# A change to a kernel

A Trainium2 kernel in Tile. Each change is traced through the code before it is run; then its result is given, and at the end why.

## The inputs

From the reference program:

~~~python
kernel_name = 'mk_seq_preln_d2_jaxref_r8_b7c2e4'
~~~

The reference program's inputs, by name, type and shape:

~~~text
L0_attn_x: float32 [8, 1024, 128]
L0_attn_Wq: float32 [256, 128]
L0_attn_Wkv_down: float32 [64, 128]
L0_attn_Wk_up: float32 [256, 64]
L0_attn_Wv_up: float32 [256, 64]
L0_attn_Wo: float32 [128, 256]
L0_ffn_gate_w: float32 [14, 128]
L0_ffn_w1: float32 [14, 128, 256]
L0_ffn_b1: float32 [14, 256]
L0_ffn_w2: float32 [14, 256, 128]
L0_ffn_b2: float32 [14, 128]
L1_attn_Wq: float32 [128, 128]
L1_attn_Wk: float32 [128, 128]
L1_attn_Wv: float32 [128, 128]
L1_attn_Wo: float32 [128, 128]
L1_ffn_router_w: float32 [8, 128]
L1_ffn_W1: float32 [8, 128, 512]
L1_ffn_b1: float32 [8, 512]
L1_ffn_W2: float32 [8, 512, 128]
L1_ffn_b2: float32 [8, 128]
~~~

## The kernel

This version passes the check below. Parts that the changes do not touch are left out, as marked.

~~~python
from contextlib import ExitStack
from types import SimpleNamespace
import concourse.bass as bass
import concourse.tile as tile
from concourse import mybir
from concourse._compat import with_exitstack
F32 = mybir.dt.float32
BF16 = mybir.dt.bfloat16
U32 = mybir.dt.uint32
AF = mybir.ActivationFunctionType
ALU = mybir.AluOpType
AX = mybir.AxisListType
PSUM = bass.MemoryType.PSUM
P = 128
NB = 8
T = 1024
D = 128
CPB = T // P
NCHUNK = NB * CPB
# ... lines 20 to 23 left out
E0, F0 = 14, 256
K0 = F0 // P
CAP0 = NB * T
TW0 = 256
TI0 = TW0 // P
NT0 = 2 * NB * T // TW0 + E0 - 1
SOONER = 6
NT0_SOON = (2 * SOONER * T - E0 * (TW0 - 1)) // TW0
NT0_REST = NT0 - NT0_SOON
NT0_MAIN = 72 - NT0_SOON
REG0 = TW0 + CAP0
ROWS0 = E0 * REG0 + TW0
# ... lines 36 to 39 left out
SUB = 64
LOW = 3e38
PAIR = 2
NPAIR = NCHUNK // PAIR
FEPS = 1e-6
E1, F1 = 8, 512
K1 = F1 // P
CAP1 = 1280
STEPS1 = 29
UNIT = 16
BLK = 512
# ... lines 51 to 57 stand in the diff
L_END = L_B2 + D
C_ID, C_CAUS, C_LOW, C_BD, C_HM, C_I14, C_I8, C_SCAN = 0, 128, 264, 392, 536, 540, 554, 562
C_SEL = 192
C_E0 = 626
C_TW = C_E0 + E0
C_J = C_TW + CAP0 // TW0
C_TOK = C_J + NT0
C_END = C_TOK + NCHUNK
@with_exitstack
def tile_two_layers(
    ctx: ExitStack,
# ... lines 69 to 71 left out
):
    nc = tc.nc
    keep = ctx.enter_context(tc.tile_pool(name="keep", bufs=1))
    stat = ctx.enter_context(tc.tile_pool(name="stat", bufs=2))
    xs = []
    for b in range(NB):
        xb = keep.tile([P, CPB, D], F32, name=f"x{b}", tag=f"x{b}")
# ... lines 79 to 83 left out
    ident = cst[:, C_ID:C_ID + P]
# ... lines 85 to 90 left out
    ones = keep.tile([P, P], F32, name="ones")
# ... lines 92 to 95 left out
    def keep_busy(bank, n):
        for _ in range(n):
            nc.tensor.matmul(
                bank.rearrange("p (a b) -> p a b", a=2), lhsT=ones_b[:, :P],
                rhs=ones_b.unsqueeze(1).to_broadcast([P, 2, 2 * P]), start=True, stop=True,
            )
    last_dve = []
    class Recorded:
        def __getattr__(self, name):
            def issue(*args, **kw):
                ins = getattr(nc.vector, name)(*args, **kw)
# ... lines 107 to 109 left out
    vec = Recorded()
# ... lines 111 to 113 left out
    def filled(tab, name, rest, ne, grid=None):
        per = CAP0 // TW0
        if grid is None:
            grid = tab.tile([P, ne, per], F32, name=f"grid{name}", bufs=1)
        nc.vector.tensor_tensor(
            grid, rest.unsqueeze(2).to_broadcast([P, ne, per]),
            cst[:, C_TW:C_TW + per].unsqueeze(1).to_broadcast([P, ne, per]), ALU.is_gt,
        )
        tiles = tab.tile([P, ne], F32, name=f"tiles{name}")
        nc.vector.tensor_reduce(tiles, grid, AX.X, ALU.add)
        upto = tab.tile([P, ne], F32, name=f"upto{name}")
        nc.vector.tensor_tensor_scan(upto, ones[:, :ne], tiles, 0.0, ALU.mult, ALU.add)
        return tiles, upto
    def leads(tab, name, base, ne):
        lead = tab.tile([P, ne + 1], F32, name=f"lead{name}")
        nc.vector.memset(lead[:, ne:], float(ne * REG0))
        nc.vector.tensor_tensor(lead[:, :ne], base, cst[:, C_E0:C_E0 + ne], ALU.add)
        hop = tab.tile([P, ne], F32, name=f"hop{name}")
        nc.vector.tensor_tensor(hop, lead[:, 1:], lead[:, :ne], ALU.subtract)
        return lead, hop
    def of_tiles(tab, name, lead, hop, upto, ne):
        j = cst[:, C_TOK:C_TOK + 1]
        past, hops = (tab.tile([P, ne], F32, name=f"{name}{which}") for which in ("past", "hops"))
        nc.vector.tensor_scalar(past, upto, j, None, ALU.is_le)
        nc.vector.tensor_tensor(hops, past, hop, ALU.mult)
        both = tab.tile([P, 2], F32, name=f"both{name}")
        nc.vector.tensor_reduce(both[:, 0:1], hops, AX.X, ALU.add)
        nc.vector.scalar_tensor_tensor(both[:, 0:1], j, float(TW0), both[:, 0:1], ALU.mult, ALU.add)
        nc.vector.tensor_scalar(both[:, 0:1], both[:, 0:1], lead[:, 0:1], float(ne * REG0), ALU.add, ALU.min)
        nc.vector.tensor_reduce(both[:, 1:2], past, AX.X, ALU.add)
        nc.vector.tensor_scalar(both[:, 1:2], both[:, 1:2], float(ne - 1), None, ALU.min)
        return both
    def numbered(tab, name, both, ps, nt):
        for i in range(2):
            nc.tensor.transpose(ps[:, i, :], both[:, i:i + 1], ident)
        def copies():
            numbers = [tab.tile([1, nt], mybir.dt.int32, name=f"{name}_j{i}") for i in range(2)]
            for i in range(2):
# ... lines 152 to 170 stand in the diff
            if j not in held:
                n = min(6, nt - j)
                _, values = nc.values_load_multi_w_load_instructions(
                    table[0:1, j:j + n], engines=[engine], min_val=0, max_val=top,
                    skip_runtime_bounds_check_because="the table is clamped where it is made",
                )
                held.update(zip(range(j, j + n), values))
            return held.pop(j)
        return value
    def behind(ins, name, kind=mybir.DependencyClass.NoSync):
        tc.add_manual_dep(
            ins, name, mybir.DependencyInfo(kind, mybir.DependencyReason.DATA), reason="the order of issue"
        )
    layer0 = ctx.enter_context(ExitStack())
    routes = layer0.enter_context(tc.tile_pool(name="routes", bufs=1))
    dram = ctx.enter_context(tc.tile_pool(name="dram", bufs=1, space=bass.MemoryType.DRAM))
    rows_in = dram.tile([ROWS0, D], F32, name="rows_in")
    rows_out = dram.tile([NT0 * TW0, D], F32, name="rows_out")
    shares = routes.tile([P, 2, NB, CPB], F32, name="shares")
    counts = routes.tile([P, E0], F32, name="counts")
    nc.gpsimd.memset(counts, 0.0)
# ... lines 192 to 194 left out
    tab0 = layer0w.enter_context(tc.tile_pool(name="b_tab", bufs=1, side="right"))
    chosen = tab0.tile([P, 2, NB, CPB], F32, name="chosen")
    ranks = tab0.tile([P, 2, NB, CPB], F32, name="ranks")
    def tiles0(blob, tables, work, bank, first, last):
        engines = mybir.EngineType.SP, mybir.EngineType.DVE
        tops = E0 * REG0, E0 - 1
        looks = {}
        def look(j, i):
            soon = j < NT0_SOON
# ... lines 204 to 209 left out
        def fetch(j):
            r = look(j, 0)
            t = work.tile([P, TI0, D], F32, name="xr", bufs=6)
            ins = tc.keep_in_program_order(nc.sync.dma_start(
                out=t, in_=rows_in[bass.ds(r, TW0), :].rearrange("(p i) d -> p i d", i=TI0)
            )).ins
            if j < NT0_SOON:
                tc.declare_no_dep(ins, group="late_rows", reason="whole tiles of earlier rows")
                tc.add_to_no_dep_group("fetched", ins)
            return t
        def stage(j):
            e = look(j, 1)
            t = work.tile([P, 1, B_END], F32, name="wt", bufs=4)
            vec.tensor_copy(t, blob[:, bass.ds(e, 1), :])
            return t[:, 0, :]
        def turn(t):
            ps = bank((P, TI0, P), "px")
            for i in range(TI0):
                nc.tensor.transpose(ps[:, i, :], t[:, i, :], ident)
            xt = work.tile([P, TW0], F32, name="xt", bufs=3)
            nc.scalar.copy(xt, ps.rearrange("p i t -> p (i t)"))
            return xt
# ... lines 232 to 256 left out
        made, ahead = [], [fetch(j) for j in range(first, min(first + 4, last))]
        weights = [stage(j) for j in range(first, first + 2)]
        t = ahead.pop(0)
        ready = [(t, turn(t))]
# ... lines 261 to 276 left out
    with ExitStack() as ph:
        wts = ph.enter_context(tc.tile_pool(name="a_w", bufs=1))
        work = ph.enter_context(tc.tile_pool(name="a_work", bufs=2))
        powers = ph.enter_context(ExitStack())
        exps = [
            powers.enter_context(tc.tile_pool(name=f"a_exps{i}", bufs=n, side="right")) for i, n in enumerate((1, 2, 4))
        ]
        exps[0].tile([P, E0 * B_END - 4 * 4 * BLK], F32, name="room")
        stat0 = ph.enter_context(tc.tile_pool(name="a_stat", bufs=2))
        big = layer0w.enter_context(tc.tile_pool(name="a_big", bufs=7, space=PSUM))
# ... lines 287 to 336 left out
        def bank(shape=(P, BLK), name="big"):
            return big.tile(list(shape), F32, name=name, tag="big")
        class Norm:
            def __init__(self, b, c0, n, xn, xt):
                self.b, self.c0, self.n, self.xn, self.xt = b, c0, n, xn, xt
                self.off = stat0.tile([P, n], F32, name=f"off{n}", bufs=3)
                self.st = stat0.tile([P, n, 6], F32, name=f"bnst{n}", bufs=2)
# ... lines 344 to 448 left out
        nums, dens, tops = {}, {}, []
# ... lines 450 to 467 left out
        def settle(n, qb, late=False):
# ... lines 469 to 474 left out
                turned = work.tile([P, BLK // 32, 32], F32, name="dens", bufs=1)
# ... lines 476 to 478 left out
                s = work.tile([P, BLK // 32, 32], F32, name="dens", bufs=1)
# ... lines 480 to 492 left out
        moving = []
# ... lines 494 to 497 left out
            def __init__(self, b, c0, n):
                self.b, self.c0, self.n = b, c0, n
                self.shape = [P, n, E0]
                self.flat = "p c e -> p (c e)"
                self.copy = nc.scalar.copy if n == CPB else vec.tensor_copy
                self.stat = stat0
                self.kept = {} if not c0 else {
                    name: routes.tile([P, CPK, *rest], F32, name=f"{name}_late")
                    for name, rest in (("pr", (E0,)), ("top2", ()))
                }
# ... lines 508 to 526 left out
            def tile(self, name, shape=None, **kw):
                if self.stat is not stat0:
                    return self.stat.tile(shape or self.shape, F32, name=f"{name}_late", bufs=1)
                return stat0.tile([P, CPB, *(shape or self.shape)[2:]], F32, name=name, **kw)[:, :self.n]
# ... lines 531 to 563 left out
                rest = self.tile("rest", bufs=1)
# ... lines 565 to 582 left out
            def softmax(self):
                self.p1, self.p2 = (self.tile(name, [P, self.n]) for name in ("p1", "p2"))
                vec.tensor_reduce(self.p1, self.ex, AX.X, ALU.add)
                vec.reciprocal(self.p1, self.p1)
                vec.tensor_tensor(self.p2, self.e2, self.p1, ALU.mult)
# ... lines 588 to 596 left out
                self.both = stat0.tile([P, E0, CPB + 1], F32, name="both", bufs=1)
# ... lines 598 to 602 left out
                ahead = stat0.tile([P, E0, CPB + 1], F32, name="ahead", bufs=1)
# ... lines 604 to 637 left out
                to = self.tile("to", [P, n])
# ... lines 639 to 642 left out
                def move(j, spaced):
                    ins = nc.gpsimd.indirect_dma_start(
                        out=rows_in, out_offset=bass.IndirectOffsetOnAxis(ap=at[:, j:j + 1], axis=0),
                        in_=xn[:, c0 + j, :], in_offset=None,
                    )
                    tc.declare_no_dep(ins.ins, group="rows_in", reason="rows are distinct")
                    tc.add_to_no_dep_group("rows_in", ins.ins)
                    if b >= SOONER:
                        tc.declare_no_dep(ins.ins, group="fetched", reason="whole tiles of earlier rows")
                        tc.add_to_no_dep_group("late_rows", ins.ins)
                    tc.keep_in_program_order(ins)
                    if spaced:
                        behind(ins.ins, last_dve[0], mybir.DependencyClass.Sync)
                    last_move[:] = [ins.ins.name]
# ... lines 657 to 712 left out
        def at(h, f, *args):
            todo[h].append(lambda: f(*args))
# ... lines 715 to 759 left out
        def complete(b, h0):
            f, norm = Finish(b, 0, CPB), []
            last = b == NB - 2
# ... lines 763 to 773 left out
            if last:
                steps = (
# ... lines 776 to 793 left out
        def last_half():
            h0, f, norm = 64 * (NB - 1) + 1, Finish(NB - 1, 0, CPK), []
            product(h0 + 46, f.project, 0)
            at(h0 + 47, lambda: norm.append(f.norm()))
            for i in range(2):
                at(h0 + 47, lambda i=i: norm[0].stats(2 * i))
            at(h0 + 47, lambda: norm[0].power()())
            at(h0 + 48, lambda: norm[0].offset())
            for i in range(2):
                at(h0 + 48 + i, lambda i=i: norm[0].scaled(2 * i))
            product(h0 + 50, lambda: norm[0].turned(0))
            product(h0 + 51, f.logits)
            product(h0 + 58, f.rank)
            for h, step in zip((52, 53, 53, 54, 55, 55, 56, 59, 60, 60), (
                f.first, f.exponentials, f.second, f.third, f.fourth, f.exponential2, f.count, f.places, f.softmax,
                f.weights,
            )):
                at(h0 + h, step)
        soon = SimpleNamespace()
        def soon_total():
            ps = bank((P, E0), "tot")
            nc.tensor.matmul(ps, lhsT=ones, rhs=counts, start=True, stop=True)
            def less():
# ... lines 817 to 835 stand in the diff
                soon.numbers = copies()
            return copy
        for f in range(NB):
            frame(f)
# ... lines 840 to 848 stand in the diff
            def both():
                invert()
                at(h + wait, divide())
            at(h + 1, both)
        def summed(h, n, qb, e):
            add_up(n, qb, e, True, True)
            settle_soon(h, n, qb, 5 if h + LEAD + 5 < STEPS else 2)
        SPLIT = 5
        weighing, follow, tie = None, [], []
        h = 0
        for n, qb in blocks:
            for kc in range(CPB):
                for hp in range(2):
                    quiet = h + LEAD >= STEPS
                    if hp == 0:
                        e = exps[1 if h // 2 % 6 > 3 else 2].tile([P, 4, BLK], F32, name="e")
                    ahead = apart.pop(h)
                    if hp == 0 and not quiet:
                        if spreading and h % HALVES == 2 * SPLIT:
                            ahead.append(split)
                        for piece in ahead:
# ... lines 870 to 912 left out
                    if kc % 2 == 1 and hp == 1 and not quiet:
                        if kc == 1:
                            total = exps[0].tile([P, 4, BLK], F32, name="total", bufs=2)
                        for i in range(4):
                            ins = pinned(
# ... lines 918 to 926 left out
                    if hp == 1:
                        weighing = (n, qb, kc, e)
                        if kc % 2 == 0:
                            first = e
# ... lines 931 to 941 left out
        blob = layer0w.enter_context(
            tc.tile_pool(name="blob", bufs=1, side="right", reuse_waits="tile")
# ... lines 944 to 947 left out
        tile_work = tiling.enter_context(
            tc.tile_pool(name="b_work", bufs=2, side="right", reuse_waits="tile")
        )
        by_hand = {mybir.EngineType.PE, mybir.EngineType.DVE, mybir.EngineType.Activation}
        hand.enter_context(tc.manual_schedule(engines=by_hand))
        tables0 = SimpleNamespace(soon=soon.numbers)
        run = tiles0(blob, tables0, tile_work, bank, 0, NT0_SOON + NT0_MAIN)
# ... lines 955 to 970 left out
        def logits():
            f.logits()()
# ... lines 973 to 986 left out
            rest, tables0.base = (tile_work.tile([P, E0], F32, name=f"{name}_rest") for name in ("rest", "base"))
            nc.vector.scalar_tensor_tensor(rest, soon.taken, float(-TW0), ps, ALU.mult, ALU.add)
            _, tables0.upto = filled(tile_work, "_rest", rest, E0)
            nc.vector.scalar_tensor_tensor(tables0.base, tables0.upto, float(-TW0), ps, ALU.mult, ALU.add)
        def rest_leads():
            tables0.lead, tables0.hop = leads(tile_work, "_rest", tables0.base, E0)
        def rest_of_tiles():
            tables0.both = of_tiles(tile_work, "_rest", tables0.lead, tables0.hop, tables0.upto, E0)
# ... lines 995 to 998 left out
        def places():
# ... lines 1000 to 1006 left out
            for b in range(0, NB, 2):
                for k in range(2):
# ... lines 1009 to 1022 left out
                    to, lm, bk = mine
# ... lines 1024 to 1033 left out
        for piece in (
            invert, divided, projected, measured, scaled, lambda: norm.turned(0), logits, chosen_once, chosen_twice, counted, ranked, f.places, rest_total,
            rest_leads, rest_of_tiles, rest_numbered, rest_copied,
        ):
# ... lines 1038 to 1044 left out
    wts1 = ctx.enter_context(tc.tile_pool(name="c_w", bufs=1))
# ... lines 1046 to 1055 left out
    counts1 = keep.tile([P, E1], F32, name="counts1")
    rows1 = dram.tile([ROWS1, RW1], F32, name="rows1")
# ... lines 1058 to 1081 left out
    def warm():
        row = wts1.tile([P, D], F32, name="unread")
# ... lines 1084 to 1091 left out
    for i, _ in enumerate(run):
# ... lines 1093 to 1097 left out
        next(placing, None)
    assert next(placing, None) is None
    hand.close()
    tiling.close()
    crowd0 = nc.values_load(
        over0, min_val=0, max_val=NT0, skip_runtime_bounds_check_because="it is made of counts",
    )
    with tc.If(crowd0 > 0):
        with ExitStack() as ph:
            crowd_work = ph.enter_context(tc.tile_pool(name="f_work", bufs=2, reuse_waits="tile"))
            with tc.manual_schedule(engines=by_hand):
                for _ in tiles0(blob, tables0, crowd_work, bank, NT0_SOON + NT0_MAIN, NT0):
                    pass
    layer0w.close()
    pv = keep.tile([P, E1, NCHUNK], F32, name="pv")
# ... lines 1113 to 1118 stand in the diff
        stat1 = ph.enter_context(tc.tile_pool(name="c_stat", bufs=2))
        pk = ph.enter_context(tc.tile_pool(name="c_pk", bufs=1, space=PSUM))
        pm = ph.enter_context(tc.tile_pool(name="c_pm", bufs=3, space=PSUM))
        ph.enter_context(tc.manual_schedule(
            engines={mybir.EngineType.PE, mybir.EngineType.DVE, mybir.EngineType.Activation}
        ))
        PPB = CPB // PAIR
        TP = PAIR * P
        gots, accs, norms, xns, xTs, qks, qms, kks, ams = ({} for _ in range(9))
        states, oTs, os_, atts, rows, xT2s = ({} for _ in range(6))
        def at_pair(p):
            b, i = divmod(p, PPB)
            return b, slice(PAIR * i, PAIR * i + PAIR)
        def tokens_of(p):
            b, cs = at_pair(p)
            return rows[b][:, cs, D:2 * D]
        def stats(p):
# ... lines 1136 to 1144 left out
            ins = tc.keep_in_program_order(nc.gpsimd.tensor_tensor(rs, ve, mhalf[:, :PAIR], ALU.pow)).ins
# ... lines 1146 to 1168 left out
        def gather(p, i):
# ... lines 1170 to 1172 left out
            for k in range(2):
                ins = tc.keep_in_program_order(nc.gpsimd.indirect_dma_start(
                    out=gots[p][:, i, k, :], out_offset=None, in_=rows_out,
                    in_offset=bass.IndirectOffsetOnAxis(
# ... lines 1177 to 1180 left out
        def weigh1(p):
            b, cs = at_pair(p)
            if p % PPB == 0:
                rows[b] = work.tile([P, CPB, RW1], F32, name="row", bufs=5)
# ... lines 1185 to 1335 left out
        def project_out(p):
            attT = atts.pop(p)
            py = pm.tile([P, PAIR, D], F32, name="py", tag="pm")
# ... lines 1339 to 1354 left out
        moving = []
        class Route:
            def __init__(self, b, c0, n):
                self.b, self.c0, self.n = b, c0, n
                self.shape = [P, n, E1]
            def tile(self, name, shape=None):
                return stat1.tile([P, CPB, *(shape or self.shape)[2:]], F32, name=name, bufs=1)[:, :self.n]
            def logits(self):
                lg = pm.tile(self.shape, F32, name="lg", tag="pm")
                for j in range(self.n):
                    c = self.c0 + j
                    nc.tensor.matmul(
                        lg[:, j, :], lhsT=xT2s[self.b][:, c * P:(c + 1) * P], rhs=router_sb, start=True, stop=True
                    )
                mx = self.tile("mx1", [P, self.n])
                nc.vector.tensor_reduce(mx, lg, AX.X, ALU.max)
                self.pr = self.tile("pr1")
                nc.vector.tensor_tensor(
                    self.pr, lg, mx.unsqueeze(2).to_broadcast(self.shape), ALU.subtract
                )
            def exponentials(self):
                self.ex = self.tile("ex1")
                nc.scalar.activation(self.ex, self.pr, AF.Exp)
            def softmax(self):
                self.top = self.tile("top", [P, self.n])
                nc.vector.tensor_reduce(self.top, self.ex, AX.X, ALU.add)
                nc.vector.reciprocal(self.top, self.top)
# ... lines 1382 to 1389 left out
                self.oh = self.tile("oh")
# ... lines 1391 to 1393 left out
            def count(self):
                n = self.n
                mine, ahead = (stat1.tile([P, E1, CPB + 1], F32, name=name, bufs=1) for name in ("mine", "ahead1"))
                if n < CPB:
                    nc.vector.memset(mine, 0.0)
                nc.vector.tensor_copy(mine[:, :, 0], counts1)
                nc.vector.tensor_copy(mine[:, :, 1:n + 1].rearrange("p e c -> p c e"), self.oh)
                flat = "p e c -> p (e c)"
                nc.vector.tensor_tensor_scan(
                    ahead.rearrange(flat), restart1.rearrange(flat), mine.rearrange(flat), 0.0, ALU.mult, ALU.add
                )
                nc.vector.tensor_copy(counts1, ahead[:, :, CPB])
                self.mine, self.ahead = mine[:, :, 1:n + 1], ahead[:, :, :n]
            def rank(self):
                ps = pm.tile([P, E1, self.n], F32, name="rk", tag="pm")
                flat = "p e c -> p (e c)"
                nc.tensor.matmul(ps.rearrange(flat), lhsT=below, rhs=self.mine, start=True, stop=False)
                nc.tensor.matmul(ps.rearrange(flat), lhsT=ones, rhs=self.ahead, start=False, stop=True)
                self.pick = self.tile("cand1")
                nc.vector.tensor_tensor(self.pick, ps.rearrange("p e c -> p c e"), self.oh, ALU.mult)
            def places(self):
                b, c0, n = self.b, self.c0, self.n
                to = self.tile("to1", [P, n])
                nc.vector.tensor_reduce(to, self.pick, AX.X, ALU.add)
# ... lines 1418 to 1424 stand in the diff
                    pv[:, :, c0:c0 + self.n].rearrange("p e c -> p c e"), self.oh,
# ... lines 1426 to 1438 stand in the diff
            )
            behind(ins, last.name)
            since.append(ins.name)
        def gather_to(n):
            for h in range(gathered[0], min(n, PAIR * NPAIR)):
                gather(*divmod(h, PAIR))
            gathered[0] = max(n, gathered[0])
        def stage(p, f, *args):
            if 0 <= p < NPAIR:
                f(p, *args)
        def scatter(n):
            for _ in range(n):
                if moving:
                    moving.pop(0)()
# ... lines 1453 to 1457 left out
        slots = {}
        def planned(t, r, plan):
            pieces = (
                r.logits, r.choose, r.exponentials, r.count, r.softmax, r.rank, r.places, r.keep_top,
            )
            for f, (n, slot) in zip(pieces, plan):
                slots.setdefault((t + n, slot), []).append(f)
        late_half.stat = stat1
        slots[5, 2] = [late_half.exponentials, late_half.exponential2]
        slots[6, 1] = [late_half.softmax]
        slots[7, 1] = [late_half.weights]
        for b in range(NB - 2):
            planned(PPB * b + PPB + 2, Route(b, 0, CPB), (
                (0, 2), (1, 0), (1, 0), (2, 0), (2, 0), (3, 0), (3, 1), (3, 1),
            ))
# ... lines 1473 to 1478 stand in the diff
        gather_to(4)
        combined(0)
        gather_to(6)
        offset(0)
        front_norm(0)
        front_transposed(0)
        combined(1)
        gather_to(8)
        front_project(0)
        combined(2)
        gather_to(9)
        offset(1)
        front_norm(1)
        front_transposed(1)
        offset(2)
        store_nil(E1)
        for t in range(NPAIR):
            stage(t + 3, weigh1)
            stage(t, keys_values)
# ... lines 1498 to 1503 stand in the diff
            pieces(t, -1)
            gather_to(12 + 2 * t if t > 2 else (10, 13, 16)[t])
            scattered = 1 if 12 + 2 * t < PAIR * NPAIR else 2
            scatter(scattered)
            stage(t + 2, front_transposed)
            stage(t - 2, att_transposed)
            stage(t + 3, combine, 1)
            stage(t, advance, 0, 0)
            stage(t + 3, stats)
            gather_to(13 + 2 * t if t > 2 else (11, 14, 17)[t])
            scatter(scattered)
# ... lines 1515 to 1524 stand in the diff
            stage(t, advance, 1, 0)
            if t == NPAIR - 1:
# ... lines 1527 to 1532 stand in the diff
            elif t < E1 // 2 + E1:
                e = t - E1 // 2
                nc.scalar.dma_start(out=blob_1[:, e, :], in_=blob1[:, e, :])
# ... lines 1536 to 1680 stand in the diff
            ))
@with_exitstack
def dropped(ph, tc, nc, v):
    res = ph.enter_context(tc.tile_pool(name="e_res", bufs=1))
    work = ph.enter_context(tc.tile_pool(name="e_work", bufs=2))
    psum = ph.enter_context(tc.tile_pool(name="e_ps", bufs=2, space=PSUM))
    ones, pv = v.ones, v.pv
    full = [P, E1, NCHUNK]
    thr = res.tile([P, E1], F32, name="thr")
    nc.vector.memset(thr, 0.0)
    cmp = res.tile(full, F32, name="cmp")
    def wide(t):
        return t.unsqueeze(2).to_broadcast(full)
    def count(t):
        n = work.tile([P, E1], F32, name="n")
        nc.vector.tensor_reduce(n, t, AX.X, ALU.add)
        ps = psum.tile([P, E1], F32, name="pc", tag="pc")
        nc.tensor.matmul(ps, lhsT=ones, rhs=n, start=True, stop=True)
# ... lines 1699 to 1707 left out
    above = res.tile(full, F32, name="above")
# ... lines 1709 to 1711 left out
    at = res.tile(full, F32, name="at")
    nc.vector.tensor_tensor(at, pv, wide(thr), ALU.is_equal)
    flat = "p e c -> p (e c)"
    before = psum.tile(full, F32, name="pc", tag="pc")
    nc.tensor.matmul(before.rearrange(flat), lhsT=v.below, rhs=at.rearrange(flat), start=True, stop=True)
# ... lines 1717 to 1732 left out
    to = res.tile([P, NCHUNK], F32, name="to_d")
    nc.vector.scalar_tensor_tensor(to, kept, float(NB * T), v.tok, ALU.mult, ALU.add)
    rows = res.tile([P, NCHUNK], U32, name="rows_d")
    nc.vector.tensor_copy(rows, to)
    w = v.blob_1[:, 0, :]
    for blk in range(NBLK):
        row = work.tile([P, CPK, RW1], F32, name="row")
        for i in range(CPK):
            c = blk * CPK + i
            nc.gpsimd.indirect_dma_start(
                out=row[:, i, :], out_offset=None, in_=v.rows1,
                in_offset=bass.IndirectOffsetOnAxis(ap=v.where1[:, c:c + 1], axis=0),
# ... lines 1745 to 1748 left out
        xt = work.tile([P, BLK], F32, name="xt")
# ... lines 1750 to 1752 left out
            ps = psum.tile([P, BLK], F32, name="ph")
            nc.tensor.matmul(ps, lhsT=w[:, L_W1 + k * P:L_W1 + (k + 1) * P], rhs=xt, start=True, stop=True)
            nc.scalar.activation(g[:, k, :], ps, AF.Relu, bias=w[:, L_B1 + k:L_B1 + k + 1])
        py = psum.tile([P, CPK, D], F32, name="py")
# ... lines 1757 to 1779 left out
    lo, hi, group = (i.ravel() for i in np.indices((2, 2, 4)))
# ... lines 1781 to 1793 left out
def kernel(**inputs):
# ... lines 1795 to 1840 left out
    for name, v in given.items():
        v = np.ascontiguousarray(v)
        arrays[f"in_{name}"] = v
        args.append(nc.dram_tensor(f"in_{name}", v.shape, mybir.dt.from_np(v.dtype), kind="ExternalInput").ap())
    args.append(nc.dram_tensor("out_x", (NB, T, D), F32, kind="ExternalOutput").ap())
# ... lines 1846 to 1849 left out
~~~

## The check

Each version is built for the chip and then run in the instruction-level simulator with its race detector on. The run must end, and the outputs must be finite and agree with the reference within bounds. A version can fail by a data race, a semaphore race, a deadlock, NaN or inf, wrong values, a read of memory that it has not written, or a refusal by the build. The simulator fills memory that was never written with NaN and refuses most reads of bytes that still belong to an earlier tile. Tile gives a tile its slot at its first write; tiles of one tag take their slots in the order in which the code first writes them, while other ready work may be reordered; a deadlock over slots is found when the kernel is built.

## Change 1, to the kernel above

~~~diff
--- before.py
+++ after.py
@@ -51,7 +51,10 @@
 CPK = BLK // P
 NBLK = NB * T // BLK
 NT1 = NB * T // TW0 + E1 - 1
-NT1_MAIN = 36
+SOONER1 = 5
+NT1_SOON = (SOONER1 * T - E1 * (TW0 - 1)) // TW0
+NT1_REST = NT1 - NT1_SOON
+NT1_MAIN = 36 - NT1_SOON
 ROWS1 = E1 * REG0 + TW0
 RW1 = 2 * D + 1
 L_W1, L_W2, L_B1, L_B2 = 0, F1, F1 + K1 * D, F1 + K1 * D + K1
@@ -152,19 +155,33 @@
                 nc.vector.tensor_copy(numbers[i], ps[:, i, :nt])
             return numbers
         return copies
-    def expert_tables(tab, psum, ptag, counts, ne, nt, unread, fill):
-        tot = psum.tile([P, ne], F32, name="tot", tag=ptag)
-        nc.tensor.matmul(tot, lhsT=ones, rhs=counts, start=True, stop=True)
-        keep_busy(unread, 14)
-        tiles, upto = filled(tab, "1", tot, ne)
-        base = tab.tile([P, ne], F32, name="base")
-        nc.vector.scalar_tensor_tensor(base, upto, float(-TW0), tot, ALU.mult, ALU.add)
-        lead, hop = leads(tab, "1", base, ne)
-        both = of_tiles(tab, "1", lead, hop, upto, ne)
-        copies = numbered(tab, "1", both, psum.tile([1, 2, P], F32, name="both_t", tag=ptag), nt)
-        keep_busy(unread, fill)
-        row_j, exp_j = copies()
-        return SimpleNamespace(exp_j=exp_j, row_j=row_j, tot=tot, upto=upto)
+    def first_tiles(tab, soon, nt, ne, grid):
+        soon.tiles, soon.upto = filled(tab, "0", soon.rest, ne, grid)
+        yield
+        before, soon.base, soon.taken = (tab.tile([P, ne], F32, name=f"{name}0") for name in ("before", "base", "taken"))
+        vec.tensor_tensor(before, soon.upto, soon.tiles, ALU.subtract)
+        vec.tensor_scalar(soon.base, before, float(-TW0), None, ALU.mult)
+        soon.lead, soon.hop = leads(tab, "0", soon.base, ne)
+        vec.tensor_scalar(soon.taken, soon.upto, float(nt), None, ALU.min)
+        vec.tensor_scalar(before, before, float(nt), None, ALU.min)
+        vec.tensor_tensor(soon.taken, soon.taken, before, ALU.subtract)
+        yield
+        soon.both = of_tiles(tab, "0", soon.lead, soon.hop, soon.upto, ne)
+        yield
+    class Shelf:
+        def __init__(self, board):
+            self.board, self.at = board, 0
+        def tile(self, shape, dtype, name=None, **kw):
+            n = 1
+            for size in shape[1:]:
+                n *= size
+            part = self.board[:shape[0], self.at:self.at + n]
+            self.at += n
+            if dtype != F32:
+                part = part.bitcast(dtype)
+            if len(shape) == 3:
+                part = part.rearrange("p (a b) -> p a b", a=shape[1])
+            return part
     def looked_up(table, nt, engine, top):
         held = {}
         def value(j):
@@ -817,19 +834,12 @@
                 soon.rest = tab0.tile([P, E0], F32, name="rest0")
                 vec.tensor_scalar(soon.rest, ps, float(1 - TW0), None, ALU.add)
             return less
-        def soon_filled():
-            grid = work.tile([P, E0, CAP0 // TW0], F32, name="dens", bufs=1)
-            soon.tiles, soon.upto = filled(tab0, "0", soon.rest, E0, grid)
-        def soon_leads():
-            before, soon.base, soon.taken = (tab0.tile([P, E0], F32, name=f"{name}0") for name in ("before", "base", "taken"))
-            vec.tensor_tensor(before, soon.upto, soon.tiles, ALU.subtract)
-            vec.tensor_scalar(soon.base, before, float(-TW0), None, ALU.mult)
-            soon.lead, soon.hop = leads(tab0, "0", soon.base, E0)
-            vec.tensor_scalar(soon.taken, soon.upto, float(NT0_SOON), None, ALU.min)
-            vec.tensor_scalar(before, before, float(NT0_SOON), None, ALU.min)
-            vec.tensor_tensor(soon.taken, soon.taken, before, ALU.subtract)
-        def soon_of_tiles():
-            soon.both = of_tiles(tab0, "0", soon.lead, soon.hop, soon.upto, E0)
+        steps = []
+        def soon_step():
+            if not steps:
+                grid = work.tile([P, E0, CAP0 // TW0], F32, name="dens", bufs=1)
+                steps.append(first_tiles(tab0, soon, NT0_SOON, E0, grid))
+            next(steps[0])
         def soon_numbered():
             copies = numbered(tab0, "soon", soon.both, bank((1, 2, P), "both_t"), NT0_SOON)
             def copy():
@@ -840,9 +850,8 @@
         last_half()
         h0 = 64 * (NB - 1)
         product(h0 + 25, soon_total)
-        at(h0 + 47, soon_filled)
-        at(h0 + 49, soon_leads)
-        at(h0 + 51, soon_of_tiles)
+        for i in range(3):
+            at(h0 + 47 + 2 * i, soon_step)
         product(h0 + 53, soon_numbered)
         def settle_soon(h, n, qb, wait):
             invert, divide = settle(n, qb, h + LEAD >= STEPS)
@@ -1113,6 +1122,71 @@
     late = ctx.enter_context(tc.tile_pool(name="late", bufs=1))
     blob_1 = late.tile([P, E1, L_END], F32, name="blob_1")
     where1 = late.tile([P, NCHUNK], U32, name="where1")
+    out_rows = out.rearrange("b t d -> (b t) d")
+    tables1 = SimpleNamespace()
+    class Tiles1:
+        def __init__(self, numbers, last, held, bank, copy, soon=False):
+            self.held, self.bank, self.copy, self.soon = held, bank, copy, soon
+            self.row_of = looked_up(numbers[0], last, mybir.EngineType.SP, E1 * REG0)
+            self.expert_of = looked_up(numbers[1], last, mybir.EngineType.DVE, E1 - 1)
+        def fetch(self, j):
+            r = self.row_of(j)
+            t = self.held("xr", [P, TI0, RW1], F32, j)
+            ins = nc.sync.dma_start(
+                out=t.rearrange("p i d -> p (i d)"),
+                in_=rows1[bass.ds(r, TW0), :].rearrange("(p i) d -> p (i d)", i=TI0),
+            )
+            if self.soon:
+                tc.keep_in_program_order(ins)
+                tc.declare_no_dep(ins.ins, group="late_rows1", reason="whole tiles of earlier rows")
+                tc.add_to_no_dep_group("fetched1", ins.ins)
+            return t
+        def stage(self, j):
+            e = self.expert_of(j)
+            t = self.held("wt", [P, 1, L_END], F32, j)
+            nc.vector.tensor_copy(t, blob_1[:, bass.ds(e, 1), :])
+            return t[:, 0, :]
+        def turn(self, j, t):
+            ps = self.bank("px", [P, TI0, P])
+            for i in range(TI0):
+                nc.tensor.transpose(ps[:, i, :], t[:, i, :D], ident)
+            xt = self.held("xt", [P, TW0], F32, j)
+            self.copy(xt, ps.rearrange("p i t -> p (i t)"))
+            return xt
+        def hidden(self, j, w, xt):
+            g = self.held("g", [P, K1, TW0], F32, j)
+            for k in range(K1):
+                ps = self.bank("ph", [P, TW0])
+                nc.tensor.matmul(
+                    ps, lhsT=w[:, L_W1 + k * P:L_W1 + (k + 1) * P], rhs=xt, start=True, stop=True
+                )
+                nc.scalar.activation(g[:, k, :], ps, AF.Relu, bias=w[:, L_B1 + k:L_B1 + k + 1])
+            return g
+        def output(self, j, t, w, g):
+            ps = self.bank("py", [P, TI0, D])
+            for i in range(TI0):
+                for k in range(K1):
+                    nc.tensor.matmul(
+                        ps[:, i, :], lhsT=g[:, k, i * P:(i + 1) * P],
+                        rhs=w[:, L_W2 + k * D:L_W2 + (k + 1) * D], start=k == 0, stop=k == K1 - 1,
+                    )
+            at = self.held("to", [P, TI0], U32, j)
+            nc.vector.tensor_copy(at, t[:, :, 2 * D])
+            y = self.held("y", [P, TI0, D], F32, j)
+            nc.vector.tensor_tensor(
+                y, ps, w[:, L_B2:L_B2 + D].unsqueeze(1).to_broadcast([P, TI0, D]), ALU.add
+            )
+            nc.vector.tensor_tensor(y, y, t[:, :, D:2 * D], ALU.add)
+            group = "soon_out" if self.soon else "rest_out"
+            for i in range(TI0):
+                ins = nc.gpsimd.indirect_dma_start(
+                    out=out_rows, out_offset=bass.IndirectOffsetOnAxis(ap=at[:, i:i + 1], axis=0),
+                    in_=y[:, i, :], in_offset=None, bounds_check=NB * T - 1, oob_is_err=False,
+                )
+                if self.soon:
+                    tc.keep_in_program_order(ins)
+                tc.declare_no_dep(ins.ins, group=group, reason="rows are distinct")
+                tc.add_to_no_dep_group(group, ins.ins)
     with ExitStack() as ph:
         work = ph.enter_context(tc.tile_pool(name="c_work", bufs=2))
         pa = ph.enter_context(tc.tile_pool(name="c_pa", bufs=4, space=PSUM))
@@ -1418,7 +1492,10 @@
                 nc.vector.scalar_tensor_tensor(to, self.which, float(UNIT * REG0), to, ALU.mult, ALU.add)
                 cs = slice(b * CPB + c0, b * CPB + c0 + n)
                 nc.vector.tensor_scalar(where1[:, cs], to, float(TW0), None, ALU.add)
-                moving.extend(lambda c=c: move(rows[b], where1[:, b * CPB:(b + 1) * CPB], c) for c in range(c0, c0 + n))
+                moving.extend(
+                    lambda c=c: move(rows[b], where1[:, b * CPB:(b + 1) * CPB], c, b >= SOONER1)
+                    for c in range(c0, c0 + n)
+                )
             def keep_top(self):
                 c0 = self.b * CPB + self.c0
                 nc.vector.tensor_tensor(
@@ -1426,13 +1503,16 @@
                     self.top.unsqueeze(2).to_broadcast(self.shape), ALU.mult,
                 )
         moves = set()
-        def move(row, at, c):
+        def move(row, at, c, late):
             ins = nc.gpsimd.indirect_dma_start(
                 out=rows1, out_offset=bass.IndirectOffsetOnAxis(ap=at[:, c:c + 1], axis=0),
                 in_=row[:, c, :], in_offset=None,
             ).ins
             tc.declare_no_dep(ins, group="rows1", reason="rows are distinct")
             tc.add_to_no_dep_group("rows1", ins)
+            if late:
+                tc.declare_no_dep(ins, group="fetched1", reason="whole tiles of earlier rows")
+                tc.add_to_no_dep_group("late_rows1", ins)
             moves.add(ins.name)
             last = next(
                 i for i in reversed(nc.cur_bb.bb.instructions) if i.engine == ins.engine and i.name not in moves
@@ -1473,6 +1553,85 @@
         planned(NPAIR - 2, Route(NB - 2, 0, CPB), (
             (0, 2), (0, 2), (0, 2), (1, -1), (1, -1), (1, 0), (1, 1), (1, 2),
         ))
+        shelf = Shelf(keep.tile([P, CPB * D], F32, name="shelf", tag="x0"))
+        soon1 = SimpleNamespace()
+        def soon_total1():
+            ps = pm.tile([P, E1], F32, name="tot", tag="pm")
+            nc.tensor.matmul(ps, lhsT=ones, rhs=counts1, start=True, stop=True)
+            soon1.rest = shelf.tile([P, E1], F32)
+            nc.vector.tensor_scalar(soon1.rest, ps, float(1 - TW0), None, ALU.add)
+            soon1.steps = first_tiles(shelf, soon1, NT1_SOON, E1, None)
+        def soon_step1():
+            next(soon1.steps)
+        def soon_numbered1():
+            ps = pm.tile([1, 2, P], F32, name="both_t", tag="pm")
+            soon1.numbers = numbered(shelf, "soon", soon1.both, ps, NT1_SOON)()
+        slots[PPB * SOONER1 + 5, 2] = [soon_total1]
+        for i, piece in enumerate((soon_step1, soon_step1, soon_step1, soon_numbered1)):
+            slots.setdefault((PPB * SOONER1 + 6 + i // 2, 1 + i % 2), []).append(piece)
+        def soon_tiles1():
+            boxes = []
+            def held(name, shape, dtype, j):
+                if name == "xr":
+                    return keep.tile(shape, dtype, name=f"xr{j % 3}", tag=f"x{3 + j % 3}")
+                if name == "g":
+                    return keep.tile(shape, dtype, name=f"g{j % 2}", tag=f"x{1 + j % 2}")
+                if not boxes:
+                    for _ in range(2):
+                        box = Shelf(work.tile([P, CPB * RW1], F32, name="row", bufs=5))
+                        boxes.append({
+                            "wt": box.tile([P, 1, L_END], F32), "xt": box.tile([P, TW0], F32),
+                            "y": box.tile([P, TI0, D], F32), "to": box.tile([P, TI0], U32),
+                        })
+                return boxes[j % 2][name]
+            def bank(name, shape):
+                if name == "ph":
+                    return pa.tile(shape, F32, name="a")
+                return pm.tile(shape, F32, name=name, tag="pm")
+            run = Tiles1(soon1.numbers, NT1_SOON, held, bank, nc.scalar.copy, soon=True)
+            n = NT1_SOON
+            ts = [run.fetch(j) for j in range(3)]
+            yield
+            ws = [run.stage(j) for j in range(2)]
+            xts = [run.turn(j, ts[j]) for j in range(2)]
+            gs = []
+            yield
+            for j in range(n + 1):
+                if j < n:
+                    gs.append(run.hidden(j, ws[j], xts[j]))
+                yield
+                if not j:
+                    continue
+                run.output(j - 1, ts[j - 1], ws[j - 1], gs[j - 1])
+                if j + 2 < n:
+                    ts.append(run.fetch(j + 2))
+                if j + 1 < n:
+                    ws.append(run.stage(j + 1))
+                    xts.append(run.turn(j + 1, ts[j + 1]))
+                yield
+        soon_run1 = soon_tiles1()
+        def fill(t, n=1):
+            for _ in range(n):
+                if t >= NPAIR - 2:
+                    next(soon_run1, None)
+        def rest_total1():
+            ps = pm.tile([P, E1], F32, name="tot", tag="pm")
+            nc.tensor.matmul(ps, lhsT=ones, rhs=counts1, start=True, stop=True)
+            rest, tables1.base = (shelf.tile([P, E1], F32) for _ in range(2))
+            nc.vector.scalar_tensor_tensor(rest, soon1.taken, float(-TW0), ps, ALU.mult, ALU.add)
+            most, more = (shelf.tile([1, 1], F32) for _ in range(2))
+            nc.vector.tensor_reduce(most, ps[0:1, 1:], AX.X, ALU.max)
+            _, tables1.upto = filled(shelf, "_rest", rest, E1)
+            nc.vector.scalar_tensor_tensor(tables1.base, tables1.upto, float(-TW0), ps, ALU.mult, ALU.add)
+            tables1.over = shelf.tile([1, 1], mybir.dt.int32)
+            nc.vector.tensor_scalar(more, tables1.upto[0:1, E1 - 1:], float(-NT1_MAIN), 0.0, ALU.add, ALU.max)
+            nc.vector.scalar_tensor_tensor(tables1.over, most, float(-CAP1), more, ALU.add, ALU.max)
+        def rest_of_tiles1():
+            lead, hop = leads(shelf, "_rest", tables1.base, E1)
+            tables1.both = of_tiles(shelf, "_rest", lead, hop, tables1.upto, E1)
+        def rest_numbered1():
+            ps = pm.tile([1, 2, P], F32, name="both_t", tag="pm")
+            tables1.copies = numbered(shelf, "rest", tables1.both, ps, NT1_REST)
         def pieces(t, slot):
             for f in slots.pop((t, slot), ()):
                 f()
@@ -1498,6 +1657,7 @@
             stage(t + 2, front_norm)
             stage(t + 3, combine, 0)
             stage(t, scores1)
+            fill(t)
             stage(t - 1, advance, 1, 1)
             stage(t - 1, within)
             stage(t - 3, offset)
@@ -1515,10 +1675,12 @@
             stage(t - 3, back_norm)
             pieces(t, 0)
             stage(t + 1, front_project)
+            fill(t)
             stage(t, advance, 0, 1)
             pieces(t, 1)
             stage(t - 1, turned)
             stage(t - 1, divide)
+            fill(t)
             stage(t + 3, offset)
             stage(t - 3, back_transposed)
             stage(t - 2, project_out)
@@ -1527,6 +1689,9 @@
                 scatter(5)
             stage(t - 2, stats)
             pieces(t, 2)
+            fill(t)
+            if t == NPAIR - 3:
+                next(soon_run1)
             if t < E1 // 2:
                 for e in range(2 * t, 2 * t + 2):
                     store_nil(e)
@@ -1536,145 +1701,101 @@
         assert not slots
         p = NPAIR - 1
         within(p)
+        fill(p)
         att_transposed(p - 1)
         offset(p - 2)
         back_norm(p - 2)
         scatter(3)
         turned(p)
         divide(p)
+        fill(p)
         project_out(p - 1)
         back_transposed(p - 2)
         stats(p - 1)
+        fill(p)
         att_transposed(p)
+        fill(p)
         project_out(p)
         stats(p)
         offset(p - 1)
         back_norm(p - 1)
+        fill(p)
         first, second = (Route(NB - 1, c0, CPB // 2) for c0 in (0, CPB // 2))
         first.logits()
-        unread = pa.tile([P, BLK], F32, name="a")
-        keep_busy(unread, 5)
         first.choose()
         first.exponentials()
         offset(p)
         back_norm(p)
+        fill(p)
         back_transposed(p - 1)
         first.count()
         back_transposed(p)
+        fill(p)
         first.rank()
         first.places()
         scatter(4)
         second.logits()
-        keep_busy(unread, 11)
-        first.softmax()
-        first.keep_top()
+        fill(p)
         second.choose()
         second.exponentials()
         second.count()
+        fill(p)
         second.rank()
+        rest_total1()
+        fill(p)
         second.places()
         scatter(4)
+        rest_of_tiles1()
+        fill(p, 2)
+        rest_numbered1()
+        fill(p)
+        tables1.rest = tables1.copies()
+        first.softmax()
+        first.keep_top()
         second.softmax()
+        second.keep_top()
         assert not moving
-        second.keep_top()
-    out_rows = out.rearrange("b t d -> (b t) d")
+        for _ in soon_run1:
+            pass
     with ExitStack() as ph:
-        tab = ph.enter_context(tc.tile_pool(name="d_tab", bufs=1, reuse_waits="tile"))
-        over = tab.tile([1, 1], mybir.dt.int32, name="over")
-        tables = SimpleNamespace()
-        def tiles1(main, first, last):
+        def rest_tiles1(main, first, last):
             work = main.enter_context(tc.tile_pool(name="d_work", bufs=2, reuse_waits="tile"))
             px = main.enter_context(tc.tile_pool(name="d_px", bufs=2, space=PSUM, reuse_waits="tile"))
             ph_ps = main.enter_context(tc.tile_pool(name="d_ph", bufs=4, space=PSUM, reuse_waits="tile"))
             py_ps = main.enter_context(tc.tile_pool(name="d_py", bufs=2, space=PSUM, reuse_waits="tile"))
-            if first == 0:
-                with tc.manual_schedule(engines={mybir.EngineType.PE, mybir.EngineType.DVE}):
-                    unread = ph_ps.tile([P, BLK], F32, name="unread", tag="ph")
-                    tables.__dict__.update(expert_tables(tab, px, "px", counts1, E1, NT1, unread, 42).__dict__)
-                    most = tab.tile([1, 1], F32, name="most")
-                    nc.vector.tensor_reduce(most, tables.tot[0:1, 1:], AX.X, ALU.max)
-                    more = tab.tile([1, 1], F32, name="more")
-                    nc.vector.tensor_scalar(more, tables.upto[0:1, E1 - 1:], float(-NT1_MAIN), 0.0, ALU.add, ALU.max)
-                    nc.vector.scalar_tensor_tensor(over, most, float(-CAP1), more, ALU.add, ALU.max)
-            row_of1 = looked_up(tables.row_j, NT1, mybir.EngineType.SP, E1 * REG0)
-            expert_of1 = looked_up(tables.exp_j, NT1, mybir.EngineType.DVE, E1 - 1)
-            def fetch1(j):
-                r = row_of1(j)
-                t = work.tile([P, TI0, RW1], F32, name="xr", bufs=6)
-                nc.sync.dma_start(
-                    out=t.rearrange("p i d -> p (i d)"),
-                    in_=rows1[bass.ds(r, TW0), :].rearrange("(p i) d -> p (i d)", i=TI0),
-                )
-                return t
-            def stage1(j):
-                e = expert_of1(j)
-                t = work.tile([P, 1, L_END], F32, name="wt", bufs=3)
-                nc.vector.tensor_copy(t, blob_1[:, bass.ds(e, 1), :])
-                return t[:, 0, :]
-            def turn1(t):
-                ps = px.tile([P, TI0, P], F32, name="px")
-                for i in range(TI0):
-                    nc.tensor.transpose(ps[:, i, :], t[:, i, :D], ident)
-                xt = work.tile([P, TW0], F32, name="xt", bufs=3)
-                nc.vector.tensor_copy(xt, ps.rearrange("p i t -> p (i t)"))
-                return xt
-            def hidden1(w, xt):
-                g = work.tile([P, K1, TW0], F32, name="g", bufs=3)
-                for k in range(K1):
-                    ps = ph_ps.tile([P, TW0], F32, name="ph")
-                    nc.tensor.matmul(
-                        ps, lhsT=w[:, L_W1 + k * P:L_W1 + (k + 1) * P], rhs=xt, start=True, stop=True
-                    )
-                    nc.scalar.activation(g[:, k, :], ps, AF.Relu, bias=w[:, L_B1 + k:L_B1 + k + 1])
-                return g
-            def output1(t, w, g):
-                ps = py_ps.tile([P, TI0, D], F32, name="py")
-                for i in range(TI0):
-                    for k in range(K1):
-                        nc.tensor.matmul(
-                            ps[:, i, :], lhsT=g[:, k, i * P:(i + 1) * P],
-                            rhs=w[:, L_W2 + k * D:L_W2 + (k + 1) * D], start=k == 0, stop=k == K1 - 1,
-                        )
-                at = work.tile([P, TI0], U32, name="to", bufs=4)
-                nc.vector.tensor_copy(at, t[:, :, 2 * D])
-                y = work.tile([P, TI0, D], F32, name="y", bufs=4)
-                nc.vector.tensor_tensor(
-                    y, ps, w[:, L_B2:L_B2 + D].unsqueeze(1).to_broadcast([P, TI0, D]), ALU.add
-                )
-                nc.vector.tensor_tensor(y, y, t[:, :, D:2 * D], ALU.add)
-                for i in range(TI0):
-                    ins = nc.gpsimd.indirect_dma_start(
-                        out=out_rows, out_offset=bass.IndirectOffsetOnAxis(ap=at[:, i:i + 1], axis=0),
-                        in_=y[:, i, :], in_offset=None, bounds_check=NB * T - 1, oob_is_err=False,
-                    )
-                    tc.declare_no_dep(ins.ins, group="out", reason="rows are distinct")
-                    tc.add_to_no_dep_group("out", ins.ins)
+            psum = {"px": px, "ph": ph_ps, "py": py_ps}
+            bufs = {"xr": 6, "wt": 3, "xt": 3, "g": 3, "y": 4, "to": 4}
+            def held(name, shape, dtype, j):
+                return work.tile(shape, dtype, name=name, bufs=bufs[name])
+            def bank(name, shape):
+                return psum[name].tile(shape, F32, name=name)
             with tc.manual_schedule(
                 engines={mybir.EngineType.PE, mybir.EngineType.DVE, mybir.EngineType.SP}
             ):
-                made, ahead = [], [fetch1(j) for j in range(first, min(first + 4, last))]
+                run = Tiles1(tables1.rest, last, held, bank, nc.vector.tensor_copy)
+                made, ahead = [], [run.fetch(j) for j in range(first, min(first + 4, last))]
                 t = ahead.pop(0)
-                ready = [(t, stage1(first), turn1(t))]
+                ready = [(t, run.stage(first), run.turn(first, t))]
                 for j in range(first, last):
                     if j + 4 < last:
-                        ahead.append(fetch1(j + 4))
+                        ahead.append(run.fetch(j + 4))
                     if ahead:
                         t = ahead.pop(0)
-                        ready.append((t, stage1(j + 1), turn1(t)))
+                        ready.append((t, run.stage(j + 1), run.turn(j + 1, t)))
                     t, w, xt = ready.pop(0)
-                    made.append((t, w, hidden1(w, xt)))
+                    made.append((j, t, w, run.hidden(j, w, xt)))
                     if len(made) > 1:
-                        output1(*made.pop(0))
-                output1(*made.pop(0))
+                        run.output(*made.pop(0))
+                run.output(*made.pop(0))
         with ExitStack() as main:
-            tiles1(main, 0, NT1_MAIN)
+            rest_tiles1(main, 0, NT1_MAIN)
         crowd = nc.values_load(
-            over, min_val=0, max_val=NB * T,
+            tables1.over, min_val=0, max_val=NB * T,
             skip_runtime_bounds_check_because="it is made of counts",
         )
         with tc.If(crowd > 0):
             with ExitStack() as main:
-                tiles1(main, NT1_MAIN, NT1)
+                rest_tiles1(main, NT1_MAIN, NT1_REST)
             dropped(tc, nc, SimpleNamespace(
                 pv=pv, ones=ones, below=below, scanmask=scanmask, ident=ident, blob_1=blob_1,
                 tok=cst[:, C_TOK:C_TOK + NCHUNK], where1=where1, rows1=rows1, out_rows=out_rows,
~~~

### Trace

1. Hunks, in order.
- Constants: `SOONER1 = 5`, `NT1_SOON = (5120 - 2040) // 256 = 12`, `NT1 = 39`, `NT1_REST = 27`, `NT1_MAIN = 24`.
- `expert_tables` removed. `first_tiles` (generator) and `Shelf` (column views of one tile) added.
- Layer 0: three `soon_*` functions become `soon_step` at `h0 + 47, 49, 51`.
- `Tiles1`: fetch, stage, turn, hidden, output; groups `fetched1`, `late_rows1`, `soon_out`, `rest_out`.
- `move` gets `late = b >= 5`.
- `shelf` on tag `x0`, `xr` on `x3..x5`, `g` on `x1, x2`, two boxes on tag `row`, PSUM tags `pm` and `a`.
- `fill(t)` calls in the loop and tail; two `keep_busy` calls removed; `first.softmax` and `first.keep_top` moved later.
- `rest_tiles1` runs tiles 0..23, and 24..26 under the `If`.

2. Layer 0 refactor. The generator issues the same instructions at the same three steps, with `nt = NT0_SOON`. The `dens` grid is still first written at `h0 + 47`. Nothing changes there.

3. Shelf space. The board has 1024 columns.
- Soon tables: rest 8, grid 256, tiles and upto 16, before/base/taken 24, lead and hop 17, past/hops/both 18, numbers 24. Sum 363.
- Rest tables: 16 + 2 + 272 + 1 + 17 + 18 + 54 = 380. Total 743, inside 1024.
- A box has 8 × 257 = 2056 columns. `L_B2 = 512 + 512 + 4 = 1028`, `L_END = 1156`; with 256 + 256 + 2 the sum is 1670, inside.
- `xr` is 514 columns, `g` is 1024, both within an `x` slot of 1024, so `keep` does not grow.

4. Does `soon_total1` read `counts1` after exactly five batches? `PPB = 4`, so its slot is (25, 2). `Route(b).count` sits at (4b + 8, 0): batch 4 at (24, 0), batch 5 at (28, 0). At t = 25 `counts1` holds batches 0..4. The assignment `slots[25, 2] = [...]` could overwrite a plan. Slot-2 plans are `late_half`'s exponentials at 5, `logits` at t = 4b + 6 (6, ..., 26) and batch 6's at 30 and 31, so (25, 2) is free. The steps land at (26,1), (26,2), (27,1), (27,2), in order.

5. Are twelve whole tiles guaranteed? `rest = count - 255`, and the grid counts thresholds below it. With thresholds 0, 256, ... (the lines filling `C_TW` are left out) that is floor(count / 256) per expert. The sum is at least (5120 - 8 × 255) / 256 = 12.03, so twelve exist. With `base = -256 × before`, tile j starts at the expert's offset plus (j - before) × 256, inside rows of batches 0..4.

6. Are those rows landed when `fetch` reads `rows1`? The first three fetches are traced at the end of t = 29. Batch 4's `places` is at (25, 1), queueing 8 moves. `scattered` is 1 while 12 + 2t < 64, so t ≤ 25, and 2 after that. Two `scatter` calls per trip give 4 moves at t = 26 and 4 at t = 27, which drains batch 4. The fetch is exempt only from `late_rows1` (b ≥ 5), so it keeps its dependence on the earlier moves. Late rows rank at count or above in each expert, beyond any whole tile of earlier rows, so the exemption covers disjoint bytes.

7. Slots of `x0..x5`. `shelf` is first written at t = 25, `xr0..2` at the end of t = 29, `g0` at t = 30. Each needs the old `xs[b]` released. Front stages run at t + 3 at most, so pairs of batch 5 (20..23) are finished by then, and `tokens_of` reads `rows`, not `xs`. The remaining readers of `xs` are left out.

8. Ring order inside `soon_tiles1`.
- j = 0: `hidden(0)` writes `g0` from `ws[0]`, `xts[0]`.
- j = 1: `hidden(1)`, then `output(0)` reads `ts[0]`, `ws[0]`, `gs[0]`. `fetch(3)` then retakes `x3`, and `stage(2)`, `turn(2)` rewrite box 0 after `output(0)`.
- j = 2: `hidden(2)` retakes `x1` after `output(0)` was traced.
- j = 9: `fetch(11)` is the last fetch. j = 10 stages tile 11; j = 12 outputs tile 11.
- `y` and `to` of box j % 2 are rewritten two tiles later. The scatter's reads are ordinary tracked accesses of the box tile.

Every rewrite follows its readers in trace order.

9. Tag `row`, `bufs=5`, is the sharpest question. `rows[b]` is made in `weigh1(4b)` at t = 4b - 3, so `rows[7]` at t = 25. In order of allocation the boxes are ninth and tenth, first written by `stage(0)` and `stage(1)` in the first `fill` of t = 30. Five slots must then hold `rows[5]`, `rows[6]`, `rows[7]` and two boxes, so `rows[3]` and `rows[4]` must be released. Step 6 shows batch 4's moves traced by t = 27. Three plus two is five, and no later `row` tile is asked of this pool. No cycle forms, even if `rows[5]` is still being moved.

10. PSUM tags `pm` (3 slots) and `a` (4). Each new tile is consumed in the same piece: `px` by the copy, `py` by the add, `ph` by the activation. `rest_numbered1` holds `both_t` across one `fill(p)`, which takes `py` then `px`; that is three slots, and `py` frees at once. In `rest_total1` all reads of `ps` are traced together. Each VectorE instruction has one PSUM input, as the Trainium skill, "PSUM — Partial Sum Buffer", requires. In `output`, group i = 0 finishes before i = 1 starts, so the second `start` clears bits only of finished data. What passing stages hold across a `fill` is left out.

11. Moved `first.softmax`. `Route.tile` uses `bufs=1` per name. Trace order is now `first.exponentials` (writes `ex1`), `second.logits`, `second.choose`, `second.exponentials` (writes a new `ex1`), and only afterwards `first.softmax`, which reads `first.ex`. Did the old order differ? It ran `first.softmax()` and `first.keep_top()` before `second.choose()`. So the readers of `first.ex` and `first.oh` came before the second writes.

12. Following it. The tag `ex1` has one slot. `second.ex` needs `first.ex` released, which needs `first.softmax`'s `tensor_reduce(self.top, self.ex, ...)` on VectorE. Tag `oh` likewise: `self.oh = self.tile("oh")` for `second` needs `first.oh` released, whose last reader is `first.keep_top`. The block runs under `tc.manual_schedule` for PE, DVE and Activation. `second.count` does `nc.vector.tensor_copy(mine[...], self.oh)` and is traced ahead of `first.keep_top` on the same VectorE queue. It needs `second.oh` written, which needs the slot, which needs `first.keep_top`, which stands behind `second.count`. The Trainium skill, "PSUM — Partial Sum Buffer", states that the VectorE queue is strict FIFO. This is a cycle over the `oh` slot. The line writing `oh` is left out, but the printed reader alone closes the loop.

13. Remaining places. `rest_total1` follows `second.count`, so totals are complete. Rest tiles start at taken × 256 - (ceil × 256 - remainder) and may overlap soon rows or the nil region. Overlapped `out_rows` writes of `rest_out` stay ordered after `soon_out`, being separate groups. Removing `keep_busy` drops only an unread bank.

14. Weighing. Steps 2 to 10 close. Step 12 gives a slot cycle on `oh` that holds on every schedule keeping the traced VectorE order, and it is met at build, before any data moves. It fails only if the manual schedule allowed `first.keep_top` to move ahead. The forecast is a deadlock over slots.

Verdict before the run: it deadlocks (chance of passing: 10 in 100).

### Result

The version deadlocked.

~~~text
DeadlockException: Deadlock detected!
Tile ex1_22225 (needed by I-22226, InstActivation from kernel.py::1451) is waiting for a slot of tag 'ex1' (without tag= or offset=, a tile's tag is its name) of pool 'c_stat' (bufs=1); all of that tag's slots are held by ex1_22105.
Tile xr1_22280 (needed by I-22281, InstDMACopy from kernel.py::1135) is waiting for a slot of tag 'x4' of pool 'keep' (bufs=1); all of that tag's slots are held by xr1_22033.
Tile oh_22223 (needed by I-22224, InstTensorTensor from kernel.py::1465) is waiting for a slot of tag 'oh' (without tag= or offset=, a tile's tag is its name) of pool 'c_stat' (bufs=1); all of that tag's slots are held by oh_22103.
If the tiles on a line above must be live at the same time, raise bufs= for their tag or give some of them another tag.
  line 1967, in kernel: with tile.TileContext(nc) as tc:
~~~

## Trying a fix

Step 12 found it. `oh_22223` and `ex1_22225` are `second`'s tiles, while `oh_22103` and `ex1_22105` are `first`'s, released only by the moved `first.keep_top` and `first.softmax`. `xr1_22280` is likely downstream, waiting on `output` reads queued behind. Both readers must precede `second.choose`.

~~~diff
--- before.py
+++ after.py
@@ -1737,4 +1737,6 @@
         second.logits()
         fill(p)
+        first.softmax()
+        first.keep_top()
         second.choose()
         second.exponentials()
@@ -1751,6 +1753,4 @@
         fill(p)
         tables1.rest = tables1.copies()
-        first.softmax()
-        first.keep_top()
         second.softmax()
         second.keep_top()
~~~

With both readers traced before `second.choose`, the one slot of `ex1`, `oh` and `top` passes from `first` to `second` in queue order, and `output` can release `x4`. No tile or space is added. The main risk is a second fault hidden until now: a race over `rows1` or `out_rows`, or wrong rest tables. Steps 5, 6 and 13 argue against those, though the latter part of the kernel has not yet run. Chance of passing: 80 in 100.

The patched version passed the check.

The pass confirms the order of the two readers. The patch cures the fault, keeps the soon tiles and all `fill` calls, and gives up only the later placing of two calls. `released only by` is loose for `oh`: `first.count` and `first.rank` read it too, and `first.keep_top` last. That `second.choose` writes `oh` rests on left-out lines. The patched version was not run on a chip.

## Why change 1 failed

A tag with one slot cannot be written anew while a reader of its old tile is queued, on an in-order queue, behind the new tile's write or users, or behind work that waits for them. The slot count comes from `bufs=1` in `Route.tile`, and the order from `tc.manual_schedule`, whose engines include VectorE.

The earlier kernel had the same one-slot tiles. It was protected by running `first.softmax()` and `first.keep_top()` before `second.choose()`.

On a chip. The build stops while the instructions are being ordered, so no program exists and nothing reaches a chip.

The trace in hindsight. Steps 11 and 12 decided it, with the right cause. Step 12 closed the cycle from the printed reader of `oh`, the writer being left out; the message's wait at I-22224 confirms it.

Step 10 is false in saying that the `fill(p)` after `rest_numbered1` takes `py` then `px`. Counting the yields of `soon_tiles1`, that call runs `hidden(10)`, which takes only tag `a`. So `both_t` meets no other `pm` tile there, and the step's conclusion holds.

Step 9 counts the boxes as ninth and tenth, which assumes that `rows[0]` is made before the loop, presumably in `combined(0)`, whose lines are left out. Its conclusion stands, since the patched version keeps that tag unchanged and passed.

Steps 5, 7 and 10 rested on left-out lines (`C_TW`, readers of `xs`, PSUM holders); the patched version keeps that arithmetic and those tags. The trace named no second fault, and the run showed none.

To carry over. When a reader is moved later in a manually scheduled block, list the tiles it reads and their tags' `bufs`. Find the newer tile that needs the old tile's slot, which is the next tile where the tag has one slot. Where the schedule lists the reader's engine: if that tile is now written or read earlier on that engine, or if earlier work on it waits for such a use, the order closes a slot cycle.
